# A change to a kernel

A Trainium2 kernel in raw Bass. Each change is traced through the code before it is run; then its result is given, and at the end why.

## The inputs

The reference program's inputs, by name, type and shape:

~~~text
x: float32 [4, 512, 256]
ctx_1024: float32 [4, 512, 256]
fside_BxSxS2_0: float32 [4, 512, 512]
mask_BxS2_ik0: int32 [4, 512]
g_xattn: float32 [2]
g_ffn: float32 [2]
L0_xattn_WQ_w: float32 [256, 256]
L0_xattn_WQ_b: float32 [256]
L0_xattn_WK_w: float32 [256, 256]
L0_xattn_WK_b: float32 [256]
L0_xattn_WV_w: float32 [256, 256]
L0_xattn_WV_b: float32 [256]
L0_xattn_WO_w: float32 [256, 256]
L0_xattn_WO_b: float32 [256]
L0_ffn_w_q: float32 [256, 512]
L0_ffn_w_k: float32 [256, 512]
L0_ffn_w_gate: float32 [256, 64]
L0_ffn_value_experts: float32 [8, 8, 256, 64]
L0_ffn_output_experts: float32 [8, 8, 64, 256]
L1_xattn_ln_gamma: float32 [256]
L1_xattn_ln_beta: float32 [256]
L1_xattn_w_q: float32 [256, 1024]
L1_xattn_w_kv: float32 [256, 2048]
L1_xattn_w_out: float32 [1024, 256]
L1_xattn_b_out: float32 [256]
L1_xattn_gate: float32 [1]
L1_ffn_w_q: float32 [2048, 256]
L1_ffn_keys: float32 [8, 64, 2, 128]
L1_ffn_expert_down: float32 [4096, 256]
L1_ffn_expert_up: float32 [4096, 256]
L1_ffn_norm_w: float32 [256]
~~~

## The kernel

This version passes the check below. Parts that the changes do not touch are left out, as marked.

~~~python
from contextlib import ExitStack
import numpy as np
import concourse.bass as bass
from concourse import mybir
F32 = mybir.dt.float32
BF16 = mybir.dt.bfloat16
I32 = mybir.dt.int32
U32 = mybir.dt.uint32
ALU = mybir.AluOpType
ACT = mybir.ActivationFunctionType
AX = mybir.AxisListType
P = 128
B, S, D = 4, 512, 256
QT = S // P
KC = D // P
# ... lines 16 to 20 left out
        self.sem = ctx.enter_context(nc.semaphore(name))
        self.per = per
# ... lines 23 to 33 left out
    def __init__(self, heads, dk, group, causal=False):
        self.heads, self.dk, self.group, self.causal = heads, dk, group, causal
# ... lines 36 to 38 left out
        self.groups = heads // group
        self.strip = P // group
# ... lines 41 to 43 left out
        self.order = ORDER if causal else tuple(range(QT))
# ... lines 45 to 57 left out
A_ = Attention(16, 16, 4)
B_ = Attention(8, 64, 2, causal=True)
C_ = Attention(16, 64, 2)
# ... lines 61 to 63 left out
EHI, ELO = 128, 32
def build(nc, a, out):
    with ExitStack() as ctx:
        def sb(name, shape, dt=F32):
            return ctx.enter_context(nc.sbuf_tensor(name, shape, dt))
        def sem(name):
            return ctx.enter_context(nc.semaphore(name))
        banks = ctx.enter_context(nc.psum_tensor("banks", [P, 8, 512], F32))
# ... lines 72 to 75 left out
        m["ident"] = sb("ident", [P, P])
# ... lines 77 to 79 left out
        m["big1"] = sb("big1", [P, 8192])
# ... lines 81 to 83 left out
        m["work"] = sb("work", [P, 18800])
        s = {n: sem(n) for n in ("x_loaded", "identity_made", "wb_loaded",
                                 "wc_loaded", "c_ctx_loaded", "stored", "dq_loaded", "up_loaded", "x_first_loaded", "scalars_loaded", "scalars_ready") + tuple(f"down_loaded_{n}" for n in range(4))}
# ... lines 87 to 95 stand in the diff
            turned = Signal(nc, ctx, name + "_xn_transposed", KC)
            m[name + ".turned"] = turned
            m[name + ".norm"] = Norm(nc, ctx, m, name, small, second, QT, stage, (turned, KC))
# ... lines 99 to 103 left out
def carve(m, key="work"):
    at = [0]
# ... lines 106 to 143 left out
def epilogue(nc, out, m):
    tiles = out.rearrange("b (t p) d -> p (b t) d", p=P)
    stored, first = m["s"]["stored"], m["stored_tiles"]
    with nc.Block() as block:
        @block.sync
# ... lines 149 to 155 stand in the diff
        self.m, self.x, self.xn, self.tiles = m, m["x"], xstage, tiles
        self.eps = [EPS] + ([] if second is None else [second])
        self.staged_used, self.kept = staged_used, kept
        self.kinds = [("stats", 0), ("stats", 1)]
        for r in range(len(self.eps)):
            self.kinds += [("add eps", r), ("root", r)]
# ... lines 162 to 168 left out
        self.step = Signal(nc, ctx, name + "_stat_step", 2 * tiles + (0 if second is None else 3))
        self.done = Signal(nc, ctx, name + "_xn_ready", tiles if xstage is not None else 1)
    def find_root(self, eng, b, r):
        root, n = self.r2 if r else self.rstds[b % self.kept], ROOT * r
        eng.wait_ge(self.eps_added.sem, self.eps_added.at(b, r + 1))
        eng.tensor_scalar(root.bitcast(I32), self.ve.bitcast(I32), -0.5, SEED, ALU.mult, ALU.add).then_inc(self.root_step.sem, 1)
        for k in range(NEWTON):
# ... lines 176 to 180 left out
            eng.tensor_scalar(self.t1, self.t2, -0.5, 1.5, ALU.mult, ALU.add).then_inc(self.root_step.sem, 1)
# ... lines 182 to 228 left out
def c_attention(nc, a, m):
    A = C_
    s, v = m["s"], weight_views(m)
    banks, ident, x = m["banks"], m["ident"], m["x"]
# ... lines 233 to 238 left out
    DK, T, PAIR = A.dk, A.tiles, 2
    NS, ON = 4, 12
# ... lines 241 to 246 left out
    onorm = take(ON, S)
    y, bo = take(2, D), take(D)
    low, rowsum, rinv = take(NS, PAIR), take(NS, PAIR), take(NS, PAIR)
    CW, HALF = 512, P // 2
    with ExitStack() as ctx:
# ... lines 252 to 261 left out
        av_made, on_ready = sig("av_made", T), sig("onorm_ready", T)
# ... lines 263 to 272 left out
        with nc.Block() as block:
# ... lines 274 to 297 left out
            def _(eng):
                def turn_x(b, c):
                    eng.wait_ge(norm.done.sem, norm.done.at(b, QT))
                    if b == 0 and c == 0:
                        bank = FB[0]
                    else:
                        bank = FB[1]
                    if b > 0:
                        eng.wait_ge(q_ready.sem, q_ready.at(b - 1, T - 1 + c))
                    for t in range(QT):
                        last = eng.transpose(bank[:, t * P:(t + 1) * P], xstage[:, t, c * P:(c + 1) * P], ident[:, :])
                    last.then_inc(xt_made.sem, 1)
# ... lines 310 to 479 left out
            def _(eng):
# ... lines 481 to 496 left out
                def take_values(b, c, kt, bank):
                    eng.wait_ge(v_made.sem, v_made.at(b, c * QT + kt + 1))
                    if c == 1:
                        if b:
                            eng.wait_ge(av_made.sem, av_made.at(b - 1, T))
                    elif b:
                        eng.wait_ge(av_made.sem, av_made.at(b - 1, T // 2))
                    eng.activation(vtok[:, kt, c * CW:(c + 1) * CW], bank, ACT.Copy).then_inc(v_ready.sem, 1)
# ... lines 505 to 563 left out
            def _(eng):
                def take_x(b, c):
                    eng.wait_ge(xt_made.sem, xt_made.at(b, c + 1))
                    if b >= 2:
                        eng.wait_ge(q_made.sem, q_made.at(b - 2, T))
                    eng.tensor_scalar(xnT[b % 2][:, c, :], FB[0] if b == 0 and c == 0 else FB[1], m["cols"][:, 4 + c:5 + c],
                                      m["cols"][:, 6 + c:7 + c], ALU.mult, ALU.add).then_inc(xt_ready.sem, 1)
# ... lines 571 to 585 left out
                def normalise(n):
                    eng.wait_ge(p_ready.sem, p_ready.at(0, 2 * n + 2))
                    eng.reciprocal(rinv[:, n % NS, :], rowsum[:, n % NS, :]).then_inc(rinv_ready.sem, 1)
                    eng.wait_ge(rinv_ready.sem, rinv_ready.at(0, n + 1))
                    for j in range(PAIR):
                        one = prob[:, n % NS * PAIR + j, :]
                        last = eng.tensor_scalar(one, one, rinv[:, n % NS, j:j + 1], None, ALU.mult)
                    last.then_inc(normed.sem, 1)
# ... lines 594 to 650 left out
def b_attention(nc, a, m):
    A = B_
    s, v = m["s"], weight_views(m)
    banks, ident, x = m["banks"], m["ident"], m["x"]
# ... lines 655 to 660 left out
    DK, T, PAIR = A.dk, A.tiles, 2
    HALF = P // 2
# ... lines 663 to 668 left out
    onT = [wide(T, S), take(T, S)]
# ... lines 670 to 680 left out
    late_whole, late_w, late_gate = m["A.last_whole"], v["A.wo"], m["gates"][:, 0:1]
# ... lines 682 to 687 left out
    with ExitStack() as ctx:
# ... lines 689 to 700 left out
        av_made, ot_ready = sig("av_made", T), sig("onT_ready", T)
# ... lines 702 to 707 left out
        CONSTS = 5 + A.groups
        def steps(b):
            for t in range(T):
                for i in range(QT):
                    yield t, i, A.order[i], b * STEPS + t * QT + i
# ... lines 713 to 724 stand in the diff
                                  ).then_inc(val_loaded[h], 16)
                eng.dma_start(w_out, a["B.out"]).then_inc(out_loaded, 16)
# ... lines 727 to 729 left out
            def _(eng):
                eng.memset(cneg, 0.0).then_inc(consts, 1)
                eng.wait_ge(consts, 1)
                eng.affine_select(out=cneg, in_=cneg, compare_op=ALU.is_ge, fill=CAUSAL, base=S - P,
                                  pattern=[[-1, S]], channel_multiplier=1).then_inc(consts, 1)
                eng.iota(rev, pattern=[[-1, EB]], base=EB, channel_multiplier=0,
# ... lines 736 to 741 stand in the diff
                            norm.on_gpsimd(eng, 1, part)
                        eng.wait_ge(late_made, QT)
                    eng.tensor_copy(pickers[:, g * EB:(g + 1) * EB, :].rearrange("p e (j k) -> p e j k", j=2),
                                    ident[:, g * 2 * EB:(g + 1) * 2 * EB].rearrange("p (j e) -> p e j", j=2)
                                    .unsqueeze(3).to_broadcast([P, EB, 2, DK])).then_inc(consts, 1)
# ... lines 747 to 752 left out
            def _(eng):
                def turn_x(b, c):
                    eng.wait_ge(norm.done.sem, norm.done.at(b, QT))
                    if c == 1 and b:
                        eng.wait_ge(ot_ready.sem, ot_ready.at(b - 1, T - 1))
                    elif c == 1:
                        eng.wait_ge(xt_ready.sem, xt_ready.at(b, 1))
                    elif b:
                        eng.wait_ge(q_ready.sem, q_ready.at(b - 1, T))
                    for t in range(QT):
                        last = eng.transpose(FB[:, t * P:(t + 1) * P], xstage[:, t, c * P:(c + 1) * P], ident[:, :])
                    last.then_inc(xt_made.sem, 1)
# ... lines 765 to 793 left out
                def turn_hits(b):
                    eng.wait_ge(pick.sem, pick.at(b, 8))
                    eng.wait_ge(q_ready.sem, q_ready.at(b, 1))
                    for t in range(QT):
                        last = eng.transpose(FB[0:HB * EB, t * P:(t + 1) * P],
                                             hit[:, t * HB:(t + 1) * HB, :].rearrange("p h e -> p (h e)"), ident[:, :])
# ... lines 800 to 807 stand in the diff
                    for kc in range(KC):
                        last = eng.matmul(XO[t % 2][:, 0:D], late_whole[:, kc, t * P:(t + 1) * P], late_w[:, kc, :],
# ... lines 810 to 955 left out
            def _(eng):
                def take_x(b, c):
                    eng.wait_ge(xt_made.sem, xt_made.at(b, c + 1))
                    if b:
                        eng.wait_ge(q_made.sem, q_made.at(b - 1, T))
                        eng.wait_ge(val_made.sem, val_made.at(b - 1, VU))
                    eng.activation(xnT[:, c, :], FB, ACT.Copy).then_inc(xt_ready.sem, 1)
# ... lines 963 to 1037 left out
            def _(eng):
# ... lines 1039 to 1173 left out
                    if b == B - 1:
                        update(b - 1)
# ... lines 1176 to 1181 stand in the diff
    banks, ident, x = m["banks"], m["ident"], m["x"]
    SB, TB = [banks[:, j, :] for j in range(4)], banks[:, 4:6, :]
    OB, MB = banks[:, 6, :], banks[:, 7, :]
    wq, wk, wv, wo, bo = (v["A." + w] for w in ("wq", "wk", "wv", "wo", "bo"))
    gate = m["gates"][:, 0:1]
    take, big1, big2, wide = carve(m), carve(m, "big1"), carve(m, "big2"), carve(m, "wc")
    GH, DK, G, STRIP, HALF = A.group, A.dk, A.groups, A.strip, P // 2
    PER = G * QT
# ... lines 1190 to 1202 stand in the diff
    bneg = [big2(QT, S), take(QT, S)]
    mraw, mcraw = big1(S).bitcast(I32), take(QT).bitcast(I32)
    mcol, mzero = take(QT), take(QT)
    low = take(2, GH)
    stats, mv = take(QT, 6), take(QT, 2)
# ... lines 1208 to 1236 stand in the diff
    TOOK = {}
    for on_act in (True, False):
        for n, job in enumerate(job for job in JOBS if (job[0] in ON_ACT) == on_act):
            TOOK[job] = n + 1
    with ExitStack() as ctx:
        def sem(name):
            return ctx.enter_context(nc.semaphore("A_" + name))
        cols_loaded, wk_loaded, wq_loaded, wv_loaded = sem("cols_loaded"), sem("wk_loaded"), sem("wq_loaded"), sem("wv_loaded")
        wo_loaded, shift_step, shifted = sem("wo_loaded"), sem("shift_step"), sem("x_shifted")
        compacted = m["A.compacted"]
        ctx_first, ctx_rest = sem("ctx_first_loaded"), sem("ctx_rest_loaded")
        mask_loaded, bias_loaded = sem("mask_loaded"), [sem(f"bias_loaded_{t}") for t in range(QT)]
# ... lines 1249 to 1261 stand in the diff
            return (act_took if job[0] in ON_ACT else dve_took), TOOK[job]
        def bank_free(eng, job):
            sem_, count = took(JOBS[MADE[job] - 2])
            eng.wait_ge(sem_, count)
        ROWS, FOLD = 5, 4
        def fold_at(b, t):
            return FOLD * (QT * b + t) if b else FOLD * t
        def fold_rows(eng, b):
            eng.wait_ge(mask_loaded, 32 * (b + 1))
            if b:
                eng.wait_ge(fold_step, fold_at(b - 1, QT - 1))
            if b >= 2:
                eng.wait_ge(dve_took, TOOK[("k", b - 2, 1)])
# ... lines 1275 to 1277 left out
            eng.tensor_scalar(mm, mraw, 0.0, None, ALU.is_equal).then_inc(row_step, 1)
            eng.tensor_scalar(mzero, mcraw, 0.0, None, ALU.is_equal).then_inc(row_step, 1)
            eng.wait_ge(row_step, n + 2)
            eng.tensor_scalar(rows[b % 2][:, 0, :], mm, -1.0, 1.0, ALU.mult, ALU.add).then_inc(row_step, 1)
            eng.tensor_scalar(rows[b % 2][:, 1, :], mm, scale, -scale, ALU.mult, ALU.add).then_inc(row_step, 1)
            eng.tensor_scalar(mcol, mzero, -1.0, 1.0, ALU.mult, ALU.add).then_inc(row_step, 1)
        def fold_bias(eng, b, t, done, n, keep, scratch):
            eng.wait_ge(row_step, ROWS * (b + 1))
# ... lines 1286 to 1288 left out
            if b >= 2:
                eng.wait_ge(low_ready, GH * PER * (b - 1))
# ... lines 1291 to 1294 left out
            eng.tensor_scalar(keep, keep, -MASKED, MASKED, ALU.mult, ALU.add).then_inc(done, 1)
            eng.wait_ge(done, n + 3)
            eng.tensor_tensor(bneg[b % 2][:, t, :], keep, scratch, ALU.subtract).then_inc(done, 1)
        def find_root(eng, b):
# ... lines 1299 to 1301 left out
            eng.tensor_scalar(rstd.bitcast(I32), ve.bitcast(I32), -0.5, SEED, ALU.mult, ALU.add).then_inc(root_step, 1)
            for k in range(NEWTON):
# ... lines 1304 to 1308 left out
                eng.tensor_scalar(t1, t2, -0.5, 1.5, ALU.mult, ALU.add).then_inc(root_step, 1)
                eng.wait_ge(root_step, ROOT * b + 4 * k + 4)
                eng.tensor_tensor(rstd, rstd, t1, ALU.mult).then_inc(root_step, 1)
        with nc.Block() as block:
            @block.sync
            def _(eng):
                tokens = a["x"].rearrange("b (t p) d -> p (b t) d", p=P)
                context = a["ctxT"].rearrange("(c p) n -> p c n", p=P)
                def load_mask(b):
                    if b:
                        eng.wait_ge(row_step, ROWS * b)
                    eng.dma_start(mraw, a["mask"][b].rearrange("(a k) -> a k", a=1).to_broadcast([P, S])).then_inc(mask_loaded, 16)
# ... lines 1321 to 1324 left out
                def move(whole, spread, job, b, t):
                    eng.wait_ge(dve_took, TOOK[job])
                    if b:
                        eng.wait_ge(s_made, PER * (b - 1) + 2 * QT * (t + 1))
                    for g in (2 * t, 2 * t + 1):
                        for j in range(GH):
                            if b or g:
# ... lines 1332 to 1345 stand in the diff
                load_mask(0)
                eng.dma_start(wk, a["A.wkT"].rearrange("(c p) n -> p c n", p=P)).then_inc(wk_loaded, 16)
                eng.dma_start(ctxT[:, :, 0:S], context[:, :, 0:S]).then_inc(ctx_first, 16)
                eng.dma_start(wq, a["A.wqT"].rearrange("(c p) n -> p c n", p=P)).then_inc(wq_loaded, 16)
                load_bias(0, 0)
                eng.dma_start(m["cols"][:, 0:14], a["cols"]).then_inc(cols_loaded, 16)
                eng.dma_start(wv, a["A.wvT"].rearrange("(c p) n -> p c n", p=P)).then_inc(wv_loaded, 16)
# ... lines 1353 to 1355 left out
                eng.dma_start(ctxT[:, :, S:], context[:, :, S:]).then_inc(ctx_rest, 16)
                eng.dma_start(wo, a["A.woT"].rearrange("(c p) n -> p c n", p=P)).then_inc(wo_loaded, 16)
                eng.dma_start(bo, a["L0_xattn_WO_b"].rearrange("(a n) -> a n", a=1).to_broadcast([P, D])).then_inc(wo_loaded, 16)
# ... lines 1359 to 1363 left out
                for b in range(B):
                    move(qc, qs, ("q", b, 1), b, 1)
                    move(kc_, ks, ("k", b, 1), b, 1)
                    if b + 1 < B:
                        for t in range(QT):
                            if b + t == 0:
                                eng.wait_ge(fold_first, FOLD)
                            else:
# ... lines 1372 to 1387 stand in the diff
                    eng.wait_ge(root_step, ROOT * (b + 1))
                    eng.wait_ge(s["x_loaded"], 16)
                    eng.wait_ge(job_made, MADE[("x", b - 1, 1)])
# ... lines 1391 to 1394 left out
                def shift_x(b):
# ... lines 1396 to 1400 left out
                    for t in range(QT):
                        xt = x[:, b * QT + t, :]
                        eng.tensor_tensor(xt, xt, shift, ALU.add).then_inc(shifted, 1)
                eng.memset(ident[:, :], 0.0).then_inc(s["identity_made"], 1)
                eng.wait_ge(s["identity_made"], 1)
                eng.affine_select(out=ident[:, :], in_=ident[:, :], compare_op=ALU.not_equal, fill=1.0,
# ... lines 1407 to 1430 stand in the diff
            def _(eng):
                def keys_first():
                    eng.wait_ge(wk_loaded, 16)
                    eng.wait_ge(ctx_first, 16)
                    for kc in range(KC):
                        for j in range(GH):
                            last = eng.matmul(SB[0][STRIP * j:STRIP * (j + 1), :], wk[:, kc, DK * j:DK * j + STRIP],
                                              ctxT[:, kc, 0:S], start=(kc == 0), stop=(kc == KC - 1))
                    last.then_inc(job_made, 1)
                def queries_first():
                    eng.wait_ge(wq_loaded, 16)
                    eng.wait_ge(act_took, TOOK[("x", 0, 1)])
# ... lines 1443 to 1446 left out
                    last.then_inc(job_made, 1)
                def turn_x(b, c, bank):
                    eng.wait_ge(staged, QT if b == 0 else QT + b)
                    if b:
                        eng.wait_ge(job_made, MADE[("q", b - 1, 1)])
                        bank_free(eng, ("x", b, c))
                    for t in range(QT):
                        last = eng.transpose(bank[:, t * P:(t + 1) * P], xstage[:, t, c * P:(c + 1) * P], ident[:, :])
                    last.then_inc(job_made, 1)
                def queries(b, t, bank):
                    if bank is MB and b + t:
                        bank_free(eng, ("q", b, t))
                    eng.wait_ge(act_took, TOOK[("x", b, 1)])
# ... lines 1460 to 1462 left out
                    last.then_inc(job_made, 1)
                def keys(b, t, bank):
# ... lines 1465 to 1471 left out
                    last.then_inc(job_made, 1)
                def values(b, c, bank):
# ... lines 1474 to 1477 left out
                    for i in range(2):
                        at = b * S + (2 * c + i) * P
# ... lines 1480 to 1482 left out
                    last.then_inc(job_made, 1)
                def constant():
                    bank_free(eng, ("const",))
                    eng.wait_ge(cols_loaded, 16)
                    eng.wait_ge(wo_loaded, 32)
                    for kc in range(KC):
# ... lines 1489 to 1505 stand in the diff
                    last.then_inc(job_made, 1)
                def keep_busy(bank, times):
                    for _ in range(times):
                        eng.matmul(bank, ident[:, :], m["wab"][:, 0:512], start=True, stop=True)
                def scores(n):
                    b, i = divmod(n, PER)
                    g, qt = divmod(i, QT)
                    if n == 0:
                        eng.wait_ge(dve_took, TOOK[("qg",)])
                    elif qt == 0:
                        eng.wait_ge(strips[g], strips_at(b, g))
                    if n:
                        eng.wait_ge(low_ready, GH * n)
# ... lines 1519 to 1522 left out
                def turn_probs(n, pair):
                    eng.wait_ge(p_ready, GH * n + 2 * pair + 2)
# ... lines 1525 to 1536 left out
                def weigh(p, part):
                    b, g = divmod(p // 2, G)
                    if part == 0:
                        eng.wait_ge(pt_act, 2 * p + 2)
                        eng.wait_ge(pt_dve, 2 * p + 2)
                        if p % 2 == 0 and p:
                            eng.wait_ge(o_taken, p // 2)
                    eng.wait_ge(act_took, TOOK[("v", b, part)])
                    if p == 0:
                        eng.wait_ge(ones_made, 2)
                    for kt in (2 * part, 2 * part + 1):
                        for j in range(GH):
                            last = eng.matmul(OB[STRIP * j:STRIP * (j + 1), p % 2 * 2 * P:(p % 2 + 1) * 2 * P],
                                              vtok[b % 2][:, kt, g * GH + j, :], pT[p % 2][:, j, kt, :],
                                              start=(kt == 0), stop=(kt == QT - 1))
                    last.then_inc(av_made, 1)
                eng.wait_ge(s["identity_made"], 2)
                keys_first()
                for c in range(KC):
                    turn_x(0, c, SB[1 + c])
                queries_first()
                values(0, 0, TB[:, 0, :])
                scores(0)
# ... lines 1560 to 1587 stand in the diff
                        values(b + 1, 1, MB)
                    if 5 < n <= LAST and slot(n) is None:
                        sem_, count = took([slot(k) for k in range(n) if slot(k) is not None][-1])
                        eng.wait_ge(sem_, count)
                        keep_busy(MB, 1)
                    if 1 <= n <= LAST:
                        turn_probs(n - 1, 1)
                    if n >= 3 and (n - 3) // 2 < LAST // 2:
                        weigh((n - 3) // 2, (n - 3) % 2)
                    if n > LAST:
                        eng.wait_ge(low_ready, GH * LAST)
                        keep_busy(SB[0], 2)
            @block.scalar
            def _(eng):
                def take_x(b, c, bank):
                    eng.wait_ge(job_made, MADE[("x", b, c)])
                    eng.activation(xnT[:, c, :], bank, ACT.Copy).then_inc(act_took, 1)
                def take_values(b, c, bank):
                    eng.wait_ge(job_made, MADE[("v", b, c)])
                    if b >= 2:
                        eng.wait_ge(av_made, PER * (b - 1))
                    eng.activation(vtok[b % 2][:, 2 * c:2 * c + 2, :, 0:DK],
                                   bank.rearrange("p (t h r) -> p t h r", t=2, r=DK), ACT.Copy).then_inc(act_took, 1)
                def take_pair(n):
                    eng.wait_ge(t_made, 2 * n + 1)
                    if n >= 4 and n % 2 == 0:
                        eng.wait_ge(av_made, n - 2)
                    at = n % 2 * P
                    eng.activation(pT[n // 2 % 2][:, 0:2, :, at:at + P].rearrange("p j k (f q) -> p (j k) f q", f=2),
                                   TB.rearrange("p f (c q) -> p c f q", q=HALF), ACT.Copy).then_inc(pt_act, 1)
                def spread_probs(n, j):
                    eng.wait_ge(low_ready, GH * n + j + 1)
                    one = prob[:, n % 2, j, :]
# ... lines 1621 to 1645 stand in the diff
                        take_o((n - 6) // QT)
            @block.vector
            def _(eng):
# ... lines 1649 to 1652 left out
                def add_eps(b):
# ... lines 1654 to 1656 left out
                    eng.tensor_scalar(ve, mv[:, :, 1], EPS, None, ALU.add).then_inc(stat_step, 1)
                def take_first(job, out, bank, col, row):
                    eng.wait_ge(job_made, MADE[job])
                    eng.scalar_tensor_tensor(out=out, in0=bank, scalar=m["cols"][:, col:col + 1], in1=rows[0][:, row, :],
                                             op0=ALU.add, op1=ALU.mult).then_inc(dve_took, 1)
                def take_queries(b, t, bank):
                    eng.wait_ge(job_made, MADE[("q", b, t)])
                    eng.wait_ge(row_step, ROWS * (b + 1))
# ... lines 1665 to 1667 left out
                    eng.scalar_tensor_tensor(out=qc[:, t, :], in0=bank, scalar=m["cols"][:, t:t + 1], in1=rows[b % 2][:, 1, :],
                                             op0=ALU.add, op1=ALU.mult).then_inc(dve_took, 1)
                def take_keys(b, t, bank):
                    eng.wait_ge(job_made, MADE[("k", b, t)])
                    eng.wait_ge(row_step, ROWS * (b + 1))
# ... lines 1673 to 1675 left out
                    eng.scalar_tensor_tensor(out=kc_[:, t, :], in0=bank, scalar=m["cols"][:, 2 + t:3 + t], in1=rows[b % 2][:, 0, :],
                                             op0=ALU.add, op1=ALU.mult).then_inc(dve_took, 1)
                def lowest(n, j):
                    b, i = divmod(n, PER)
                    qt = i % QT
                    if j == 0:
# ... lines 1682 to 1685 left out
                            eng.wait_ge(fold_first, FOLD)
                        elif i < QT:
# ... lines 1688 to 1701 stand in the diff
                        eng.wait_ge(av_made, n - 2)
                    at = n % 2 * P
                    eng.tensor_copy(pT[n // 2 % 2][:, 2:4, :, at:at + P].rearrange("p j k (f q) -> p (j k) f q", f=2),
                                    TB.rearrange("p f (c q) -> p c f q", q=HALF)).then_inc(pt_dve, 1)
                def add_constant():
                    eng.wait_ge(job_made, MADE[("const",)])
                    eng.wait_ge(wo_loaded, 32)
                    eng.tensor_tensor(shift, MB[:, 0:D], bo, ALU.add).then_inc(dve_took, 1)
                    eng.wait_ge(dve_took, TOOK[("const",)])
                    eng.tensor_scalar(shift, shift, gate, None, ALU.mult).then_inc(shift_step, 2)
                def update(b, t, bank):
                    eng.wait_ge(job_made, MADE[("out", b, t)])
                    eng.wait_ge(shifted, QT * b + t + 1)
                    xt = x[:, b * QT + t, :]
                    eng.scalar_tensor_tensor(out=xt, in0=bank[:, 0:D], scalar=gate, in1=xt, op0=ALU.mult, op1=ALU.add
                                             ).then_inc(dve_took, 1)
# ... lines 1718 to 1728 left out
                                  ).then_inc(s["scalars_ready"], 1)
                eng.wait_ge(cols_loaded, 16)
                eng.wait_ge(row_step, ROWS)
# ... lines 1732 to 1738 stand in the diff
                    if 1 <= n <= LAST:
                        take_pair(n - 1)
# ... lines 1741 to 1753 stand in the diff
                    if i in OUT_AT and 0 < b < B:
                        update(b - 1, OUT_AT.index(i), MB)
                    if i == 13 and b + 1 < B:
                        take_queries(b + 1, 0, MB)
# ... lines 1758 to 1763 left out
                    if n >= LAST - 3 and n - LAST + 3 < following.parts:
                        if n == LAST - 3:
                            eng.wait_ge(dve_took, TOOK[("out", 0, QT - 1)])
                            eng.wait_ge(job_made, MADE[("x", B - 1, 1)])
# ... lines 1768 to 1771 left out
    at = slice(quarter * quart, (quarter + 1) * quart)
# ... lines 1773 to 1776 left out
        def sem(name):
            return ctx.enter_context(nc.semaphore("D_" + name))
# ... lines 1779 to 1785 left out
        self.free = [1792]
# ... lines 1787 to 1790 left out
        self.step = Signal(nc, ctx, "D_pick_step", 43)
# ... lines 1792 to 1794 left out
    kc, c = divmod(n, 2)
# ... lines 1796 to 1821 left out
def product_key_experts(nc, a, m):
    s = m["s"]
    bank, ident, x = m["bank"], m["ident"], m["x"]
# ... lines 1825 to 1830 left out
    SP = XP[:, 2 * P:2 * P + 3 * NSEL]
# ... lines 1832 to 1843 left out
    G = [spare(ELO, P), take(ELO, P)]
# ... lines 1845 to 1851 left out
    i1, i2, over = take(NSEL), take(NSEL), take(NSEL)
# ... lines 1853 to 1857 left out
    with ExitStack() as ctx:
        def sig(what, per):
            return Signal(nc, ctx, f"D_{what}", per)
        def sem(what):
            return ctx.enter_context(nc.semaphore("D_" + what))
        consts, odd_ready = sem("consts"), sem("odd_ready")
        staged, xt_made, xt_ready, sim_made, sim_ready, step = e.staged, e.xt_made, e.xt_ready, e.sim_made, e.sim_ready, e.step
# ... lines 1865 to 1873 left out
        with nc.Block() as block:
# ... lines 1875 to 1897 left out
            def _(eng):
                def turn_x(i):
                    eng.wait_ge(staged.sem, staged.at(i, 1))
                    for c in range(KC):
                        last = eng.transpose(XP[:, c * P:(c + 1) * P], xstage[:, c * P:(c + 1) * P], ident[:, :])
                    last.then_inc(xt_made.sem, 1)
# ... lines 1904 to 2035 left out
            def _(eng):
# ... lines 2037 to 2112 left out
                def onehots(i, c):
# ... lines 2114 to 2116 left out
                    free = (i, 2 * c - 2) if c >= 2 else (i - 1, 2 * c + 6)
# ... lines 2118 to 2214 left out
~~~

## The check

Each version is built for the chip and then run in the instruction-level simulator with its race detector on. The run must end, and the outputs must be finite and agree with the reference within bounds. A version can fail by a data race, a semaphore race, a deadlock, NaN or inf, wrong values, a read of memory that it has not written, or a refusal by the build. The simulator fills memory that was never written with NaN and refuses most reads of bytes that still belong to an earlier tile.

## Change 1, to the kernel above

~~~diff
--- before.py
+++ after.py
@@ -87,9 +87,10 @@
         m["s"] = s
         m["D"] = first_tile(nc, ctx, m)
         m["stats"] = sb("stats", [P, 128])
-        m["A.dve_took"] = sem("A_dve_took")
+        m["A.o_taken"], m["A.weighted"], m["A.sums_moved"] = sem("A_o_taken"), sem("A_heads_weighted"), sem("A_sums_moved")
+        m["A.newton_step"] = sem("A_newton_step")
         m["A.compacted"] = [sem(f"A_compacted_{g}") for g in range(A_.groups)]
-        m["A.onorm"] = m["work"][:, 16752:17776].rearrange("p (a b) -> p a b", b=S)
+        m["A.last_heads"], m["A.sums"] = m["work"][:, 16752:17264], m["work"][:, 17264:17776]
         m["A.last_whole"] = m["work"][:, 17776:18800].rearrange("p (a b) -> p a b", b=S)
         small, stage = carve(m, "stats"), carve(m)(QT, D)
         for name, heads, second in (("B", B_, None), ("C", C_, EPS)):
@@ -149,7 +150,7 @@
         def _(eng):
             eng.dma_start(tiles[:, first:, :], m["x"][:, first:, :]).then_inc(stored, 16)
             eng.wait_ge(stored, 16 * (m["stores"] + 1))
-NEWTON, SEED = 3, float(0x5F3759DF)
+NEWTON, SEED, INVERSE_SEED = 3, float(0x5F3759DF), float(0x7EF311C7)
 ROOT = 1 + 4 * NEWTON
 class Norm:
     def __init__(self, nc, ctx, m, name, take, second=None, tiles=QT, xstage=None, staged_used=None, kept=1):
@@ -713,12 +714,9 @@
         with nc.Block() as block:
             @block.sync
             def _(eng):
-                g = A_.groups - 1
-                eng.wait_ge(m["A.dve_took"], m["A.multiplied"])
-                for j in range(A_.group):
-                    r = (g % 2 * A_.group + j) * A_.dk
-                    eng.dma_start(late_whole[r:r + A_.dk, g // 2, :], m["A.onorm"][A_.strip * j:A_.strip * j + A_.dk, g % 2, :]
-                                  ).then_inc(m["A.compacted"][g], 16)
+                eng.wait_ge(m["A.o_taken"], B * A_.groups)
+                eng.wait_ge(m["A.weighted"], 2 * B - 1)
+                gather_heads(eng, m, m["A.last_heads"], late_whole, m["A.sums"], A_.groups - 1)
                 for h in range(HB):
                     eng.dma_start(w_val[:, :, h * EB * DK:(h + 1) * EB * DK],
                                   a["B.val"].rearrange("(c p) n -> p c n", p=P)[:, :, h * EB * DK:(h + 1) * EB * DK]
@@ -736,6 +734,7 @@
                          allow_small_or_imprecise_dtypes=True).then_inc(consts, 1)
                 for i in range(2):
                     eng.memset(hitT[i], 0.0).then_inc(consts, 1)
+                weigh_heads(eng, m, 2 * B - 1, late_whole, m["A.sums"], onT[1][:, 0, :], onT[1][:, 1, :], m["A.newton_step"])
                 for g in range(A.groups):
                     if g == A.groups - 1:
                         for part in range(norm.parts):
@@ -800,8 +799,7 @@
                     last.then_inc(hit_turned.sem, 1)
                 def late_output(t):
                     if t == 0:
-                        for g in range(A_.groups):
-                            eng.wait_ge(m["A.compacted"][g], 16 * A_.group * B)
+                        eng.wait_ge(m["A.weighted"], 2 * B)
                         eng.wait_ge(val_scaled.sem, val_scaled.at(0, VU))
                     if t >= 2:
                         eng.wait_ge(late_added, t - 1)
@@ -1176,6 +1174,33 @@
                 for c in range(GE):
                     spread_out(B - 1, c)
                 update(B - 1)
+def gather_heads(eng, m, heads, whole, sums, g):
+    A = A_
+    for j in range(A.group):
+        r, at = (g % 2 * A.group + j) * A.dk, A.strip * j + A.dk
+        eng.dma_start(sums[r:r + A.dk, :], heads[at:at + A.dk, :]).then_inc(m["A.sums_moved"], 16)
+    for j in range(A.group):
+        r, at = (g % 2 * A.group + j) * A.dk, A.strip * j
+        eng.dma_start(whole[r:r + A.dk, g // 2, :], heads[at:at + A.dk, :]).then_inc(m["A.compacted"][g], 16)
+def weigh_heads(eng, m, pair, whole, sums, inverse, product, step):
+    A = A_
+    b, kc = divmod(pair, A.groups // 2)
+    eng.wait_ge(m["A.sums_moved"], 32 * A.group * (pair + 1))
+    if pair:
+        eng.wait_ge(m["A.weighted"], pair)
+    n = (1 + 3 * NEWTON) * pair
+    eng.tensor_scalar(inverse.bitcast(I32), sums.bitcast(I32), -1.0, INVERSE_SEED, ALU.mult, ALU.add).then_inc(step, 1)
+    for k in range(NEWTON):
+        eng.wait_ge(step, n + 3 * k + 1)
+        eng.tensor_tensor(product, inverse, sums, ALU.mult).then_inc(step, 1)
+        eng.wait_ge(step, n + 3 * k + 2)
+        eng.tensor_scalar(product, product, -1.0, 2.0, ALU.mult, ALU.add).then_inc(step, 1)
+        eng.wait_ge(step, n + 3 * k + 3)
+        eng.tensor_tensor(inverse, inverse, product, ALU.mult).then_inc(step, 1)
+    eng.wait_ge(step, n + 3 * NEWTON + 1)
+    for g in (2 * kc, 2 * kc + 1):
+        eng.wait_ge(m["A.compacted"][g], 16 * A.group * (b + 1))
+    eng.tensor_tensor(whole[:, kc, :], whole[:, kc, :], inverse, ALU.mult).then_inc(m["A.weighted"], 1)
 def a_attention(nc, a, m):
     A = A_
     s, v = m["s"], weight_views(m)
@@ -1190,13 +1215,13 @@
     LAST = B * PER
     ctxT, braw = big2(KC, B * S), big2(QT, S)
     vtok = [big1(QT, A.heads, STRIP) for _ in range(2)]
-    onorm, whole = m["A.onorm"], [big1(KC, S), m["A.last_whole"]]
+    whole, sums = [big1(KC, S), m["A.last_whole"]], m["A.sums"]
     pT = [wide(GH, QT, 2 * P) for _ in range(2)]
     xstage = take(QT, D)
     prob = take(2, GH, S)
     qs, ks = take(G, S), take(G, S)
     qc, kc_ = take(2, S), take(2, S)
-    oT = big1(S)
+    oT = [big1(S), m["A.last_heads"]]
     rows = [big1(2, S), take(2, S)]
     mm, bt = take(S), take(S)
     xnT = big1(KC, S)
@@ -1208,29 +1233,26 @@
     ve, lnv, rstd, t1, t2 = (take(QT) for _ in range(5))
     shift = take(D)
     scale = DK ** -0.5
-    OUT_AT = (5, 6, 10, 12)
+    OUT_AT = (8, 9, 12, 15)
     def slot(n):
         b, i = divmod(n, PER)
         more = b + 1 < B
-        if i % QT == 3:
-            return ("mult", (n - 7) // QT) if n >= 7 and (n - 7) // QT < B * G else None
-        if i in (0, 1) and b < B:
+        if i in (0, 2) and b < B:
             return ("q" if i == 0 else "k", b, 1)
         if n == 5:
             return ("const",)
         if i in OUT_AT and 0 < b < B:
             return ("out", b - 1, OUT_AT.index(i))
-        if more and i in (2, 13):
-            return ("k" if i == 2 else "q", b + 1, 0)
-        if more and i in (8, 9):
-            return ("x", b + 1, i - 8)
-        if more and i in (4, 14):
-            return ("v", b + 1, 0 if i == 4 else 1)
+        if more and i in (4, 13):
+            return ("k" if i == 4 else "q", b + 1, 0)
+        if more and i in (10, 11):
+            return ("x", b + 1, i - 10)
+        if more and i in (6, 14):
+            return ("v", b + 1, 0 if i == 6 else 1)
         return None
     following = m["B.norm"]
-    sum_rows = v["free"][:, 0:P]
     JOBS = [("kg",), ("x", 0, 0), ("x", 0, 1), ("qg",), ("v", 0, 0), ("v", 0, 1), ("k", 0, 0), ("q", 0, 0)]
-    for n in range(LAST + 4):
+    for n in range(LAST + 3):
         JOBS += [slot(n)] if slot(n) is not None else []
     MADE = {job: n + 1 for n, job in enumerate(JOBS)}
     ON_ACT = ("x", "v")
@@ -1249,13 +1271,11 @@
         stat_step, root_step, staged = sem("stat_step"), sem("root_step"), sem("xn_staged")
         row_step, fold_step, fold_first = sem("row_step"), sem("fold_step"), sem("fold_first_step")
         ones_made = sem("ones_made")
-        job_made, act_took, dve_took = sem("job_made"), sem("act_took"), m["A.dve_took"]
-        m["A.multiplied"] = TOOK[("mult", B * G - 1)]
+        job_made, act_took, dve_took = sem("job_made"), sem("act_took"), sem("dve_took")
         strips = [sem(f"strips_loaded_{g}") for g in range(G)]
         s_made, low_ready, p_ready = sem("scores_made"), sem("low_ready"), sem("probs_ready")
         t_made, pt_act, pt_dve = sem("probs_transposed"), sem("pT_by_scalar"), sem("pT_by_vector")
-        av_made, o_taken = sem("av_made"), sem("o_taken")
-        inverted = sem("sums_inverted")
+        av_made, o_taken, weighted = sem("av_made"), m["A.o_taken"], m["A.weighted"]
         def strips_at(b, g):
             return 128 * (b + 1) if g else 128 * b
         def took(job):
@@ -1332,14 +1352,12 @@
                                 r = (g % 2 * GH + j) * DK
                                 eng.dma_start(spread[STRIP * j:STRIP * j + DK, g, :], whole[r:r + DK, t, :]
                                               ).then_inc(strips[g], 16)
-                def compact(b, g):
-                    eng.wait_ge(dve_took, TOOK[("mult", G * b + g)])
+                def gather(b, g):
+                    eng.wait_ge(o_taken, G * b + g + 1)
                     if b >= 2:
                         eng.wait_ge(job_made, MADE[("out", b - 2, QT - 1)])
-                    for j in range(GH):
-                        r = (g % 2 * GH + j) * DK
-                        eng.dma_start(whole[b % 2][r:r + DK, g // 2, :], onorm[STRIP * j:STRIP * j + DK, g % 2, :]
-                                      ).then_inc(compacted[g], 16)
+                    eng.wait_ge(weighted, (G * b + g) // 2)
+                    gather_heads(eng, m, oT[g % 2], whole[b % 2], sums, g)
                 eng.dma_start(x[:, 0:QT, :], tokens[:, 0:QT, :]).then_inc(s["x_first_loaded"], 16)
                 eng.dma_start(m["gates"][:, 0:5], a["scalars"].rearrange("(a n) -> a n", a=1).to_broadcast([P, 5])
                               ).then_inc(s["scalars_loaded"], 16)
@@ -1372,16 +1390,16 @@
                                 eng.wait_ge(fold_step, fold_at(b, t))
                             load_bias(b + 1, t)
                     if b:
-                        compact(b - 1, G - 1)
-                    compact(b, 0)
+                        gather(b - 1, G - 1)
+                    gather(b, 0)
                     if b + 1 < B:
                         move(kc_, ks, ("k", b + 1, 0), b + 1, 0)
-                    compact(b, 1)
+                    gather(b, 1)
                     if b + 1 < B:
                         move(qc, qs, ("q", b + 1, 0), b + 1, 0)
                     if b + 2 < B:
                         load_mask(b + 2)
-                    compact(b, 2)
+                    gather(b, 2)
             @block.gpsimd
             def _(eng):
                 def stage_x(b):
@@ -1407,24 +1425,30 @@
                                   base=0, pattern=[[-1, P]], channel_multiplier=1).then_inc(s["identity_made"], 1)
                 for i in range(2):
                     eng.memset(vtok[i][:, :, :, DK:STRIP], 1.0).then_inc(ones_made, 1)
-                eng.wait_ge(s["identity_made"], 2)
-                eng.tensor_copy(sum_rows.rearrange("p (j r) -> p j r", r=STRIP),
-                                ident.rearrange("p (j r) -> p j r", r=STRIP)[:, :, DK:DK + 1].to_broadcast([P, GH, STRIP])
-                                ).then_inc(ones_made, 1)
                 fold_rows(eng, 0)
                 for t in range(1, QT):
                     fold_bias(eng, 0, t, fold_step, FOLD * (t - 1), mm, bt)
                 fold_rows(eng, 1)
                 for b in range(1, B):
+                    if b >= 2:
+                        eng.wait_ge(row_step, ROWS * (b + 1))
+                        weigh_heads(eng, m, 2 * b - 3, whole[b % 2], sums, mm, bt, m["A.newton_step"])
                     find_root(eng, b)
                     stage_x(b)
                     if b == 1:
                         shift_x(0)
                     shift_x(b)
+                    if b >= 2:
+                        eng.wait_ge(weighted, 2 * b - 2)
                     for t in range(QT):
                         fold_bias(eng, b, t, fold_step, fold_at(b, t) - FOLD, mm, bt)
+                    eng.wait_ge(fold_step, fold_at(b, QT - 1))
+                    weigh_heads(eng, m, 2 * b - 2, whole[(b - 1) % 2], sums, mm, bt, m["A.newton_step"])
                     if b + 1 < B:
+                        eng.wait_ge(weighted, 2 * b - 1)
                         fold_rows(eng, b + 1)
+                weigh_heads(eng, m, 2 * B - 3, whole[B % 2], sums, mm, bt, m["A.newton_step"])
+                weigh_heads(eng, m, 2 * B - 2, whole[(B - 1) % 2], sums, mm, bt, m["A.newton_step"])
                 for part in range(following.parts):
                     following.on_gpsimd(eng, 0, part)
             @block.tensor
@@ -1489,17 +1513,10 @@
                         last = eng.matmul(MB[:, 0:D], m["cols"][:, 12 + kc:13 + kc].to_broadcast([P, P]), wo[:, kc, :],
                                           start=(kc == 0), stop=(kc == KC - 1))
                     last.then_inc(job_made, 1)
-                def sums(g):
-                    eng.wait_ge(o_taken, g + 1)
-                    bank_free(eng, ("mult", g))
-                    if g == 0:
-                        eng.wait_ge(ones_made, 3)
-                    eng.matmul(MB, sum_rows, oT, start=True, stop=True).then_inc(job_made, 1)
                 def outputs(b, t, bank):
                     bank_free(eng, ("out", b, t))
                     if t == 0:
-                        for g in range(G):
-                            eng.wait_ge(compacted[g], 16 * GH * (b + 1))
+                        eng.wait_ge(weighted, 2 * b + 2)
                     for kc in range(KC):
                         last = eng.matmul(bank[:, 0:D], whole[b % 2][:, kc, t * P:(t + 1) * P], wo[:, kc, :],
                                           start=(kc == 0), stop=(kc == KC - 1))
@@ -1560,28 +1577,26 @@
                 values(0, 1, TB[:, 1, :])
                 keys(0, 0, OB)
                 queries(0, 0, MB)
-                for n in range(LAST + 4):
+                for n in range(LAST + 3):
                     b, i = divmod(n, PER)
                     if 1 <= n < LAST:
                         scores(n)
                     if 1 <= n <= LAST:
                         turn_probs(n - 1, 0)
-                    if i % QT == 3 and n >= 7:
-                        sums((n - 7) // QT)
                     if i == 0 and b < B:
                         queries(b, 1, MB)
-                    if i == 1 and b < B:
+                    if i == 2 and b < B:
                         keys(b, 1, MB)
-                    if i == 2 and b + 1 < B:
+                    if i == 4 and b + 1 < B:
                         keys(b + 1, 0, MB)
-                    if i == 4 and b + 1 < B:
+                    if i == 6 and b + 1 < B:
                         values(b + 1, 0, MB)
                     if n == 5:
                         constant()
                     if i in OUT_AT and 0 < b < B:
                         outputs(b - 1, OUT_AT.index(i), MB)
-                    if i in (8, 9) and b + 1 < B:
-                        turn_x(b + 1, i - 8, MB)
+                    if i in (10, 11) and b + 1 < B:
+                        turn_x(b + 1, i - 10, MB)
                     if i == 13 and b + 1 < B:
                         queries(b + 1, 0, MB)
                     if i == 14 and b + 1 < B:
@@ -1621,25 +1636,26 @@
                     eng.activation(one, one, ACT.Exp, bias=low[:, n % 2, j:j + 1], scale=-1.0).then_inc(p_ready, 1)
                 def take_o(g):
                     eng.wait_ge(av_made, 4 * (g + 1))
-                    if g:
-                        eng.wait_ge(dve_took, TOOK[("mult", g - 1)])
-                    eng.activation(oT, OB, ACT.Copy).then_inc(o_taken, 1)
+                    if g >= 2:
+                        eng.wait_ge(compacted[(g - 2) % G], 16 * GH * ((g - 2) // G + 1))
+                        eng.wait_ge(m["A.sums_moved"], 16 * GH * (g - 1))
+                    eng.activation(oT[g % 2], OB, ACT.Copy).then_inc(o_taken, 1)
                 eng.wait_ge(s["scalars_loaded"], 16)
                 eng.activation(m["gates"][:, 0:5], m["gates"][:, 0:5], ACT.Tanh).then_inc(s["scalars_ready"], 1)
                 for c in range(KC):
                     take_x(0, c, SB[1 + c])
                 for c in range(2):
                     take_values(0, c, TB[:, c, :])
-                for n in range(LAST + 4):
+                for n in range(LAST + 3):
                     b, i = divmod(n, PER)
                     if 1 <= n <= LAST:
                         take_pair(n - 1)
                     for j in range(2 if n < LAST else 0):
                         spread_probs(n, j)
-                    if i in (8, 9) and b + 1 < B:
-                        take_x(b + 1, i - 8, MB)
-                    if i in (4, 14) and b + 1 < B:
-                        take_values(b + 1, 0 if i == 4 else 1, MB)
+                    if i in (10, 11) and b + 1 < B:
+                        take_x(b + 1, i - 10, MB)
+                    if i in (6, 14) and b + 1 < B:
+                        take_values(b + 1, 0 if i == 6 else 1, MB)
                     for j in range(2, GH if n < LAST else 2):
                         spread_probs(n, j)
                     if n >= 6 and (n - 6) % QT == 0:
@@ -1688,14 +1704,6 @@
                             eng.wait_ge(fold_step, fold_at(b, qt))
                     eng.tensor_tensor_reduce(prob[:, n % 2, j, :], SB[j], bneg[b % 2][:, qt, :], 1.0, 3.0e38,
                                              ALU.add, ALU.min, low[:, n % 2, j:j + 1]).then_inc(low_ready, 1)
-                def normalise(g):
-                    eng.wait_ge(job_made, MADE[("mult", g)])
-                    eng.wait_ge(o_taken, g + 1)
-                    if g >= 2:
-                        eng.wait_ge(compacted[(g - 2) % G], 16 * GH * ((g - 2) // G + 1))
-                    eng.reciprocal(onorm[:, g % 2, :], MB).then_inc(inverted, 1)
-                    eng.wait_ge(inverted, g + 1)
-                    eng.tensor_tensor(onorm[:, g % 2, :], onorm[:, g % 2, :], oT, ALU.mult).then_inc(dve_took, 1)
                 def take_pair(n):
                     eng.wait_ge(t_made, 2 * n + 2)
                     if n >= 4 and n % 2 == 0:
@@ -1732,7 +1740,7 @@
                 fold_bias(eng, 0, 0, fold_first, 0, prob[:, 1, 0, :], prob[:, 1, 1, :])
                 take_first(("kg",), ks[:, 0, :], SB[0], 11, 0)
                 take_first(("qg",), qs[:, 0, :], SB[3], 10, 1)
-                for n in range(LAST + 4):
+                for n in range(LAST + 3):
                     b, i = divmod(n, PER)
                     for j in range(GH if n < LAST else 0):
                         lowest(n, j)
@@ -1741,13 +1749,11 @@
                     if n == 0:
                         take_keys(0, 0, OB)
                         take_queries(0, 0, MB)
-                    if i % QT == 3 and n >= 7:
-                        normalise((n - 7) // QT)
                     if i == 0 and b < B:
                         take_queries(b, 1, MB)
-                    if i == 1 and b < B:
+                    if i == 2 and b < B:
                         take_keys(b, 1, MB)
-                    if i == 2 and b + 1 < B:
+                    if i == 4 and b + 1 < B:
                         take_keys(b + 1, 0, MB)
                     if n == 5:
                         add_constant()
~~~

### Trace

1. Hunks in order.
- Setup: `A.dve_took` and `A.onorm` go. `A.o_taken`, `A.weighted`, `A.sums_moved`, `A.newton_step` come in. Work columns 16752:17776 become `A.last_heads` and `A.sums`.
- `INVERSE_SEED` is added.
- B sync: the last gather moves to `gather_heads(..., 3)`. B gpsimd: `weigh_heads` for pair 7, scratch in `onT[1]`. `late_output` waits `weighted`.
- New `gather_heads` and `weigh_heads`.
- A: `oT` has two slots; MB job positions change; `mult` jobs and `sum_rows` go; loops end at `LAST + 3`.
- A sync: `compact` becomes `gather`. A gpsimd: weigh calls for pairs 0 to 6 with scratch `mm`, `bt`.
- PE `sums` goes, `outputs` waits `weighted`; ACT `take_o` waits on `compacted` and `sums_moved`; DVE `normalise` goes.

2. Layout. `A_ = Attention(16, 16, 4)` gives G = 4, GH = 4, STRIP = 32, PER = 16, LAST = 64. `vtok[..., DK:STRIP]` is set to 1.0, so each 32-row strip of OB holds 16 value rows and 16 copies of the sum. `at = A.strip * j + A.dk` picks rows 16..31 of strip j, and the second loop picks rows 0..15. Targets `r = (g % 2 * 4 + j) * 16` cover 0..127 over a pair of groups. So `sums` and `whole[:, g // 2, :]` are fully written before the 128-partition read. SBUF to SBUF DMAs within dim 0 are legal.

3. Arithmetic. Is the inverse usable? Prob entries are exp(low - x), with the smallest x giving 1, so sums are at least 1. The seed's bits are about 0x7EF311C7 minus the sum's bits, below 2^31. An initial relative error near 0.05 squares three times, below 1e-6. Each Newton step waits on the prior step: counts n+1, n+2, n+3 and at the end n+10, which matches `1 + 3 * NEWTON` = 10 per pair. All operands are SBUF, so GpSimd may use them. No fault.

4. Which slot of `whole` does each weigh take? Pair 2b-3 belongs to batch b-2, slot b%2. Pair 2b-2 belongs to batch b-1, slot (b-1)%2. After the loop, pair 5 uses `whole[0]` (batch 2) and pair 6 uses `whole[1]` (batch 3). Pair 7 uses `late_whole`, the same memory as `whole[1]`. All agree.

5. Scratch reuse of `mm`, `bt`. At b = 2 the weigh follows `row_step` >= 15, so `fold_rows(2)` has completed. The fold then waits `weighted` >= 2, meaning pair 1 is complete. After folding, `fold_step` >= `fold_at(b, 3)` (28 for b = 1) is the full count: 12 from batch 0, plus 16. `fold_rows(b + 1)` waits `weighted` >= 2b-1. Consecutive weighs are held by `weighted` >= pair. Closed.

6. Is there a cycle among sync, gpsimd and ACT? Pair 0 needs `take_o(0)` (n = 6) and `take_o(1)` (n = 10). `turn_x(1, .)` at n = 10 needs `stage_x(1)`, which stands before weigh 0. `gather(0, 2)` needs weighted 1; `take_o(4)` (n = 22) needs it. Sync issues `load_mask(2)` before `gather(0, 2)`, and `fold_rows(2)` follows weigh 0. Pair 1 needs `take_o(3)` at n = 18, while `outputs(0, 0)` at n = 24 wants weighted 2.
Middle: pair 3 needs `take_o(7)` at n = 34 and `outputs(1)` at n = 40 wants 4. The fold of batch 2 precedes weigh 2, ahead of n = 32.
Last: `gather(3, 0)` waits for out(1, 3), n = 47; pair 5 needs n = 50, `outputs(2)` at n = 56 wants 6; `take_o(15)` is at n = 66, inside range(67). In B, sync waits o_taken 16 and weighted 7, then gathers group 15. No cycle in the printed lines.

7. MB jobs. Positions per batch are 0, 2, 4, 6, 8, 9, 10, 11, 12, 13, 14, 15, with const at n = 5: no two collide. PE, ACT and DVE dispatch on the same i. `take_keys(b, 1)` at i = 2 precedes scores of g = 2 at i = 8, whose `strips[g]` wait covers the move. `following.parts` is left out; the vector loop now offers n = 61..66, six parts, and the count cannot be checked.

8. Removed waits. `ones_made` now reaches 2, and `weigh` asks 2; the wait for 3 went with `sums`. The gpsimd wait on `identity_made` 2 served only the removed copy. `onT[1]` as scratch: `late_output` waits weighted 8, and the last `consts` increments follow `late_made`, so B's first use of `pickers` stands behind the weigh; the actual writers of `onT[1]` are left out.

9. `sums` reuse. `gather` waits `weighted` >= (4b+g)//2. Group 2 (pair 1) therefore waits for pair 0's final multiply, and the Newton reads finished before it. The weigh wait is 128 * (pair + 1), the total of everything issued up to that point, because the next pair is gated. Neither the bytes nor that wait can mix.

10. `take_o(g)` reuses `oT[g % 2]` and must follow both sets of reads made by gather g-2. It waits `compacted[(g-2) % G]` and `A.sums_moved` >= 64 * (g-1). Does that second count name gather g-2's increments alone?
For g = 3: 128, gathers 0 and 1 in full; gather 2 is gated by weighted 1. Sound.
For g = 2: 64. Gather 0 issues four DMAs of 16 on `sums_moved`. Gather 1 belongs to the same pair, so its `weighted` wait is 0. It also waits `o_taken` >= 2, produced by `take_o(1)`, which has no wait on gather 0 as `if g >= 2` is false. Between the two, sync runs `move(kc_, ks, ("k", 1, 0), 1, 0)`, waiting `dve_took` and `s_made` >= 8, neither of which depends on gather 0's sums.

11. So gather 1 may be in flight before ACT's wait for 64 is met, with up to 128 increments outstanding. The 64 may be, say, 48 from gather 0 and 16 from gather 1. Then `eng.activation(oT[0], OB, ...)` may overwrite sum rows that a gather 0 DMA still reads.

12. Does the `compacted[0]` >= 64 wait close this? Those four DMAs were issued after the sums DMAs on the same queue. The Trainium skill (DMA: Bandwidth & Descriptors) says completion is not FIFO per issuing engine, and that two DMAs in flight sharing one semaphore can satisfy a threshold before the earlier one has landed. Each 16-partition DMA posts on its own rings, and `compacted` counts only the value-row DMAs. It might narrow the window, but it does not establish which increments reached `sums_moved`. The same page asks for one semaphore per in-flight slot; `compacted` is per group, `sums_moved` is not.

13. The case recurs for every even g: at g = 4 the wait is 192 with gathers 2 and 3 in one pair; at g = 14 it is 832 with gathers 12 and 13. Odd g stays sound by step 10.

14. Ranking. Layout, Newton, slot choice, scratch reuse and deadlock close. The ambiguous threshold on `A.sums_moved` in `take_o(2)` is met first and exists by structure; the overwrite of `oT[0]` is its consequence. The residual doubt is whether the detector credits the same queue's order through `compacted`. The forecast is a semaphore race reported on `A.sums_moved`.

Verdict before the run: it fails with a semaphore race (chance of passing: 30 in 100).

### Result

The version failed with a data race.

~~~text
RaceCondition: Single-core race (core 0)
WRITE(big1) without proper synchronization with prior op READ(big1) that updates A_sums_moved to 912, but this WRITE only waited on A_sums_moved >= 896. Both are SDMA packets (numbered per (queue, engine) ring, over the whole run, in the order their producers registered them): prior is packets on HWDGE queue of SP (qSPDynamicHW) engines 0,1,2,3,4,5,6,7,8,9,10,11,12,13,14,15 (#270 on engine 0); current is packets on HWDGE queue of SP (qSPDynamicHW) engines 0,1,2,3,4,5,6,7,8,9,10,11,12,13,14,15 (#288 on engine 0): the two DMAs spray these bytes over their engines differently (or the simulator do [cut]
Prior Instruction I-402 :  SP DMACopy wait:S[A_heads_weighted]>=7 out=[dt.float32@work_set+17264:[[18800, 16], [1, 512]]] in=[dt.float32@big1_set+136192:[[8192, 16], [1, 512]]] queue=qSPDynamicHW mode=Copy oob_is_err=True cce_op=AluOpType.bypass single_packet=False ant_dge_precooked=False  update:S[A_sums_moved]+=16
Current Instruction I-6176 :  SP DMACopy out=[dt.float32@big1_set+1024:[[8192, 128], [4096, 2], [1, 512]]] in=[dt.float32@in_B_val_set+1024:[[4096, 128], [524288, 2], [1, 512]]] queue=qSPDynamicHW mode=Copy oob_is_err=True cce_op=AluOpType.bypass single_packet=False ant_dge_precooked=True  update:S[B_val_loaded_2]+=16
~~~

## Trying a fix

The prior read is the first sums DMA of `gather(3, 2)`, group 14: `oT[0]` lies in `big1` (136192 = 16 * 8192 + 5120), and its increment makes `A_sums_moved` 57 * 16 = 912. B's current write, the load for `h` = 2, fills `big1` columns 5120 to 5631. B sync waits only for weighted 7; weigh 6 waited for 896, groups 0 to 13. Moving the DMA source from `onorm` to `oT` set this off. Before the value loads, sync must wait for group 14's sums, 960, and its head reads, 256 on `compacted[2]`. The 960 wait must precede group 15, whose increments would otherwise blur it. Step 10 names that blur inside A; a like wait in `gather` mends it. The message is cut after its remark on spraying.

~~~diff
--- before.py
+++ after.py
@@ -717,4 +717,6 @@
                 eng.wait_ge(m["A.o_taken"], B * A_.groups)
                 eng.wait_ge(m["A.weighted"], 2 * B - 1)
+                eng.wait_ge(m["A.sums_moved"], 16 * A_.group * (B * A_.groups - 1))
+                eng.wait_ge(m["A.compacted"][A_.groups - 2], 16 * A_.group * B)
                 gather_heads(eng, m, m["A.last_heads"], late_whole, m["A.sums"], A_.groups - 1)
                 for h in range(HB):
@@ -1358,4 +1360,5 @@
                         eng.wait_ge(job_made, MADE[("out", b - 2, QT - 1)])
                     eng.wait_ge(weighted, (G * b + g) // 2)
+                    eng.wait_ge(m["A.sums_moved"], 16 * GH * (G * b + g))
                     gather_heads(eng, m, oT[g % 2], whole[b % 2], sums, g)
                 eng.dma_start(x[:, 0:QT, :], tokens[:, 0:QT, :]).then_inc(s["x_first_loaded"], 16)
~~~

Counts 960 and 256 are the full totals of groups 0 to 14 and of group 2 over four batches, so both kinds of read of `oT[0]` end before any value load. Each gather now starts after all earlier sums, so 64 * (g - 1) in `take_o` names complete gathers. The added waits need only DMAs already issued and cannot close a cycle. What remains is a hidden fault in B, likely around `onT[1]` as scratch or the left-out `following.parts`. Chance of passing: 77 in 100.

The patched version passed the check.

The run confirms that the order behind group 14's reads cures the race. The patched version was not run on a chip. "The 960 wait must precede group 15" is too strong: 256 on `compacted[2]` alone already implies that group's sums have landed. By the same rule "mends it" is false of `gather`, where no fault stood. That wait only adds order that was not needed, and neither part of the patch was run without the other. "B sync waits only for weighted 7" leaves out its wait for `A.o_taken` 16. That wait does not help, because `take_o(15)` had waited for no more than 896 on `A.sums_moved` and for gather 13 on `compacted[1]`.

## Why change 1 failed

The Trainium skill (DMA: Bandwidth & Descriptors) gives the deciding rule: a queue spreads its DMAs over several engines, and nothing orders one engine against another except a wait on a completion semaphore. Within one ring the later write would come after the earlier read. Here the read of 16 partitions gives each engine one partition, while the load of 128 partitions gives each engine eight, so the same bytes are mostly read by one engine and written by another. Nothing on B's sync waited for the last reads of `oT[0]`, because no later `take_o` reuses that slot and pair 7's weigh runs on another engine. Before the change the vector engine's multiply was the last reader of `oT`, and sync waited for it through `A.dve_took`. A chip could be harmed, though how often was not run.

The trace in hindsight. Step 6 reached B's sync, "then gathers group 15", and stopped before the printed loads of `w_val`. Steps 9 and 10 checked only later gathers and `take_o`, so the last reader of `oT[0]` was never matched with the next owner of `big1`.

Step 12 is also wrong. It took `compacted[0]` as no proof and spoke of "its own rings". Gather 0's sum and value DMAs both have 16 partitions, so by the skill's rule k = 16, on the same engines. Each engine's increment lands after all its earlier writes, and `compacted[0]` at 64 therefore shows the sum DMAs complete. The ambiguous count of steps 10, 11 and 13 was thus covered, so the overwrite in step 11 could not happen, and the failing run's message names no such pair. Step 14, which ranked it first and forecast a semaphore race, was wrong with it. The patched version removes the ambiguity all the same, through the wait in `gather`.

To carry over. When a change makes DMAs the last readers of a buffer that a compute engine used to read, find the last trip's reads and the next phase's first write to those bytes, and check that the write is ordered behind those reads: by a wait for that trip's full count, by another awaited count that implies it, or by both DMAs putting the same bytes on the same ring. An ambiguous shared count need not do harm where an earlier wait already implies that the DMAs it counts have completed, as the wait on `compacted[0]` does here.
